# A change to a kernel

A Trainium2 kernel in Tile. Each change is traced through the code before it is run; then its result is given, and at the end why.

## The kernel

This version passes the check below. Parts that the changes do not touch are left out, as marked.

~~~python
import math
from contextlib import ExitStack
import numpy as np
import concourse.bass as bass
from concourse import mybir
from concourse._compat import with_exitstack
F32 = mybir.dt.float32
AF = mybir.ActivationFunctionType
ALU = mybir.AluOpType
AX = mybir.AxisListType
PSUM = bass.MemoryType.PSUM
DRAM = bass.MemoryType.DRAM
NOSYNC = mybir.DependencyInfo(mybir.DependencyClass.NoSync, mybir.DependencyReason.DATA)
P = 128
N = 256
NPIX = N * N
NCH = NPIX // 512
NH, HD = 4, 32
KS = 7
HC = P // 2
LN_EPS = 1e-5
LN_EXP = "natural_log_exp_and_others"
EXP_TANH = "exp_and_others"
SIGMOID = "sigmoid_and_others"
class Kernel:
    def __init__(self, tc, ins, out):
        self.tc, self.nc, self.out = tc, tc.nc, out
        self.i = ins
        self.last = {}
    def chain(self, key, ins):
        prev = self.last.get(key)
        if prev is not None:
            self.tc.add_manual_dep(ins.ins, prev, NOSYNC, reason=key)
        self.last[key] = ins.ins.name
        return ins
    def act(self, out, in_, func, bias=0.0, scale=1.0, **kw):
        return self.nc.scalar.activation(out, in_, func, bias=bias, scale=scale, **kw)
    def table(self, name, key="table"):
        return self.chain(key, self.nc.scalar.preload_act_table_set(name))
    def mm(self, out, lhsT, rhs, start=True, stop=True):
        return self.nc.tensor.matmul(out, lhsT, rhs, start=start, stop=stop)
    def column(self, pool, src, name):
        t = pool.tile([src.shape[0], 1], F32, name=name)
        self.nc.sync.dma_start(t, src.rearrange("(c o) -> c o", o=1))
        return t
    def load(self, pool, src, name):
        t = pool.tile(list(src.shape), F32, name=name)
        self.nc.sync.dma_start(t, src)
        return t
    def group_affine(self, pool, psum, stats, group, tag, whole=False):
        nc = self.nc
        mv = pool.tile([P, 2], F32, name=f"mv{tag}")
        nc.vector.bn_aggr(mv, stats)
        pm = psum.tile([P, 2], F32, name=f"pm{tag}", tag="gn")
        self.mm(pm[:, 0:1], group, mv[:, 0:1])
        mg = pool.tile([P, 1], F32, name=f"mg{tag}")
        nc.vector.tensor_copy(mg, pm[:, 0:1])
        d = pool.tile([P, 1], F32, name=f"gd{tag}")
        nc.vector.tensor_sub(d, mv[:, 0:1], mg)
        v = pool.tile([P, 1], F32, name=f"gv{tag}")
        nc.vector.scalar_tensor_tensor(v, d, d, mv[:, 1:2], ALU.mult, ALU.add)
        pv = psum.tile([P, 2], F32, name=f"pv{tag}", tag="gn")
        self.mm(pv[:, 0:1], group, v)
        sd = pool.tile([P, 1], F32, name=f"sd{tag}")
        self.chain("table", self.act(sd, pv[:, 0:1], AF.Sqrt, bias=self.eps))
        ab = pool.tile([P, 2], F32, name=f"ab{tag}")
        nc.vector.reciprocal(ab[:, 0:1], sd)
        nc.vector.scalar_tensor_tensor(ab[:, 1:2], mg, -1.0, ab[:, 0:1], ALU.mult, ALU.mult)
        if whole:
            return ab, mg, sd
        return ab
    def centering(self, pool, psum, ab, tag):
        lc = pool.tile([P, P], F32, name=f"lc{tag}")
        self.nc.vector.tensor_scalar_mul(lc, self.cmat, ab[:, 0:1])
        pc = psum.tile([P, 2], F32, name=f"pc{tag}", tag="gn")
        self.mm(pc[:, 0:1], self.cmat, ab[:, 1:2])
        cb = pool.tile([P, 1], F32, name=f"cb{tag}")
        self.nc.vector.tensor_copy(cb, pc[:, 0:1])
        return lc, cb
    def layer_norm(self, out, src, lc, cb, work, psum, key):
        nc = self.nc
        n = src.shape[-1]
        zc = psum.tile([P, n], F32, name="zc", tag="zc")
        self.mm(zc, lc, src)
        sq = work.tile([P, n], F32, name="sq", tag="sq")
        self.act(sq, zc, AF.Square, bias=cb)
        var = psum.tile([P, n], F32, name="var", tag="var")
        self.mm(var, self.omat, sq)
        rs = work.tile([P, n], F32, name="rs", tag="rs")
        self.chain(key, self.act(rs, var, AF.Ln, bias=self.eps))
        self.chain(key, self.act(rs, rs, AF.Exp, scale=-0.5))
        nc.vector.scalar_tensor_tensor(out, zc, cb, rs, ALU.add, ALU.mult)
    def constants(self, pool):
        nc = self.nc
        self.ident = self.load(pool, self.i["c_ident"], "ident")
        self.cmat = self.load(pool, self.i["c_center"], "cmat")
        self.omat = self.load(pool, self.i["c_mean"], "omat")
        self.g4 = self.load(pool, self.i["c_group4"], "g4")
        self.eps = pool.tile([P, 1], F32, name="eps")
        nc.vector.memset(self.eps, LN_EPS)
        self.eps8 = pool.tile([P, 1], F32, name="eps8")
        nc.vector.memset(self.eps8, 1e-8)
        self.zero = pool.tile([P, 1], F32, name="zero")
        nc.vector.memset(self.zero, 0.0)
        self.one = pool.tile([P, 1], F32, name="one")
        nc.vector.memset(self.one, 1.0)
    def transpose_in(self, xT, stats):
        nc, tc = self.nc, self.tc
        x = self.i["x"].rearrange("b h w c -> (b h w) c")
        with ExitStack() as c:
            io = c.enter_context(tc.tile_pool(name="p0", bufs=3))
            ps = c.enter_context(tc.tile_pool(name="p0s", bufs=3, space=PSUM))
            for b in range(NPIX // 1024):
                xin = io.tile([P, 8, P], F32, name="xin")
                nc.sync.dma_start(xin, x[b * 1024:(b + 1) * 1024].rearrange("(p t) c -> p t c", t=8))
                xo = io.tile([P, P, 8], F32, name="xo")
                pt = ps.tile([P, 8, P], F32, name="pt")
                for t in range(8):
                    nc.tensor.transpose(pt[:, t, :], xin[:, t, :], self.ident)
                for h in range(2):
                    o, i = xo[:, :, 4 * h:4 * h + 4], pt[:, 4 * h:4 * h + 4, :].rearrange("c t p -> c p t")
                    if h:
                        nc.scalar.copy(o, i)
                    else:
                        nc.vector.tensor_copy(o, i)
                xf = xo.rearrange("c p t -> c (p t)")
                for h in range(2):
                    nc.vector.bn_stats(stats[:, 2 * b + h, :], xf[:, h * 512:(h + 1) * 512])
                nc.gpsimd.dma_start(xT[:, b * 1024:(b + 1) * 1024], xf)
    def attention(self, xT, x1T, znT, biasD, stats0, stats1):
        nc, tc, I = self.nc, self.tc, self.i
        with ExitStack() as c:
            wp = c.enter_context(tc.tile_pool(name="aw", bufs=1))
            with ExitStack() as c1:
                ps0 = c1.enter_context(tc.tile_pool(name="awp", bufs=2, space=PSUM))
                ab = self.group_affine(wp, ps0, stats0, self.g4, "0")
                lc, cb = self.centering(wp, ps0, ab, "0")
                lns = self.column(wp, I["L0_conv_ln_scale"], "lns")
                lnb = self.column(wp, I["L0_conv_ln_bias"], "lnb")
                w, wb, raws = {}, {}, {}
                self.lnb = lnb
                for nm, f in (("q", -1.0 / math.sqrt(HD)), ("k", 1.0), ("v", 1.0), ("g", 1.0), ("b", -1.0)):
                    raw = raws[nm] = self.load(wp, I["L0_conv_W" + nm], "raw" + nm)
                    m = raw.shape[1]
                    pb = ps0.tile([P, 2], F32, name="pb" + nm, tag="gn")
                    self.mm(pb[:m, 0:1], raw, lnb)
                    wb[nm] = wp.tile([m, 1], F32, name="wb" + nm)
                    nc.vector.tensor_scalar_mul(wb[nm], pb[:m, 0:1], 0.5 if nm == "g" else f)
                    w[nm] = wp.tile([P, m], F32, name="w" + nm)
                    nc.vector.tensor_scalar(w[nm], raw, lns, f, ALU.mult, ALU.mult)
                wb["gn"] = wp.tile([P, 1], F32, name="wbgn")
                nc.vector.tensor_scalar_mul(wb["gn"], wb["g"], -2.0)
                vbl = wp.tile([P, P], F32, name="vbl")
                nc.vector.tensor_copy(vbl, lnb.to_broadcast([P, P]))
                pvb = ps0.tile([P, P], F32, name="pvb")
                self.mm(pvb, vbl, raws["v"])
                vb = wp.tile([P, P], F32, name="vb")
                nc.vector.tensor_copy(vb, pvb)
                wo = {"f": self.load(wp, I["L0_conv_Wo"], "wo"), "h": wp.tile([P, P], F32, name="woh")}
                nc.vector.tensor_scalar_mul(wo["h"], wo["f"], 0.5)
            with ExitStack() as c1:
                io = c1.enter_context(tc.tile_pool(name="a1", bufs=3))
                work = c1.enter_context(tc.tile_pool(name="a1w", bufs=3))
                ps = c1.enter_context(tc.tile_pool(name="a1s", bufs=2, space=PSUM))
                self.table(LN_EXP)
                for b in range(NPIX // 1024):
                    xin = io.tile([P, 1024], F32, name="xin")
                    nc.sync.dma_start(xin, xT[:, b * 1024:(b + 1) * 1024])
                    zn = io.tile([P, 1024], F32, name="zn")
                    bi = io.tile([NH, 1024], F32, name="bi")
                    for h in range(2):
                        s = slice(h * 512, (h + 1) * 512)
                        self.layer_norm(zn[:, s], xin[:, s], lc, cb, work, ps, "table")
                        pb = ps.tile([NH, 512], F32, name="pbias")
                        self.mm(pb, w["b"], zn[:, s])
                        nc.vector.tensor_scalar_add(bi[:, s], pb, wb["b"])
                    nc.gpsimd.dma_start(znT[:, b * 1024:(b + 1) * 1024], zn)
                    nc.gpsimd.dma_start(biasD[:, b * 1024:(b + 1) * 1024], bi)
            flag = self.bounded(wp, raws, w, wb)
            self.last = {}
            with tc.If(flag > 0) as small:
                self.attend_bounded(xT, x1T, znT, biasD, w, wb, vb, wo, stats1)
            self.last = {}
            with small.Else():
                self.attend_any(xT, x1T, znT, biasD, w, wb, wo, stats1)
            self.last = {}
    def bounded(self, wp, raws, w, wb):
        nc, tc = self.nc, self.tc
        V = nc.vector
        with ExitStack() as c:
            sp = c.enter_context(tc.tile_pool(name="bd", bufs=1))
            ps = c.enter_context(tc.tile_pool(name="bdp", bufs=1, space=PSUM))
            m32 = self.load(sp, self.i["c_block32"], "m32")
            wide = sp.tile([P, P], F32, name="wide")
            V.tensor_copy(wide.rearrange("c (h d) -> c h d", h=NH), w["b"].unsqueeze(2).to_broadcast([P, NH, HD]))
            bcol = {}
            sums = sp.tile([P, 8], F32, name="sums")
            junk = sp.tile([P, P], F32, name="junk")
            gram = {}
            for nm, t in (("q", w["q"]), ("k", w["k"]), ("g", w["g"]), ("b", wide)):
                pg = ps.tile([P, P], F32, name="gram" + nm)
                self.mm(pg, t, t)
                gram[nm] = sp.tile([P, P], F32, name="gr" + nm)
                V.tensor_copy(gram[nm], pg)
            V.tensor_tensor(junk, gram["q"], gram["k"], ALU.mult)
            V.tensor_tensor(junk, junk, m32, ALU.mult)
            V.tensor_reduce(sums[:, 0:1], junk, AX.X, ALU.add)
            for n, nm in ((1, "q"), (2, "k"), (5, "g"), (6, "b")):
                j2 = sp.tile([P, P], F32, name="j" + nm)
                V.tensor_tensor(j2, gram[nm], self.ident, ALU.mult)
                V.tensor_reduce(sums[:, n:n + 1], j2, AX.X, ALU.add)
            V.tensor_tensor(sums[:, 3:4], wb["q"], wb["q"], ALU.mult)
            V.tensor_tensor(sums[:, 4:5], wb["k"], wb["k"], ALU.mult)
            pb = ps.tile([P, 2], F32, name="pbw")
            rawb = sp.tile([P, P], F32, name="rawb")
            V.tensor_copy(rawb.rearrange("c (h d) -> c h d", h=NH), raws["b"].unsqueeze(2).to_broadcast([P, NH, HD]))
            self.mm(pb[:, 0:1], rawb, self.lnb)
            cst = sp.tile([P, 2], F32, name="cst")
            V.tensor_copy(cst[:, 0:1], pb[:, 0:1])
            V.tensor_copy(cst[:, 1:2], wb["g"])
            c2 = sp.tile([P, 2], F32, name="c2")
            V.tensor_tensor(c2, cst, cst, ALU.mult)
            ph = ps.tile([P, 5], F32, name="phs")
            self.mm(ph, m32, sums[:, 0:5])
            hs = sp.tile([P, 5], F32, name="hs5")
            V.tensor_copy(hs, ph)
            t = sp.tile([P, 8], F32, name="terms")
            V.tensor_scalar_mul(t[:, 0:1], hs[:, 0:1], float(P * P))
            V.tensor_tensor(t[:, 1:2], hs[:, 1:2], hs[:, 4:5], ALU.mult)
            V.tensor_tensor(t[:, 2:3], hs[:, 2:3], hs[:, 3:4], ALU.mult)
            V.tensor_scalar_mul(t[:, 1:3], t[:, 1:3], float(P))
            V.tensor_tensor(t[:, 3:4], hs[:, 3:4], hs[:, 4:5], ALU.mult)
            V.tensor_scalar_mul(t[:, 4:6], sums[:, 5:7], float(P))
            V.tensor_copy(t[:, 6:8], c2)
            self.chain("table", self.act(t, t, AF.Sqrt))
            tot = sp.tile([P, 1], F32, name="tot")
            V.tensor_reduce(tot, t, AX.X, ALU.add)
            pt = ps.tile([1, P], F32, name="ptot")
            nc.tensor.transpose(pt, tot, self.ident)
            top = sp.tile([1, 2], F32, name="top")
            V.tensor_reduce(top[:, 0:1], pt, AX.X, ALU.max)
            V.tensor_scalar(top[:, 1:2], top[:, 0:1], 30.0, 0.0, ALU.is_lt, ALU.add)
            fl = wp.tile([1, 1], mybir.dt.int32, name="flag")
            V.tensor_copy(fl, top[:, 1:2])
            return nc.values_load(fl[0:1, 0:1])
    def attend_bounded(self, xT, x1T, znT, biasD, w, wb, vb, wo, stats1):
        nc, tc = self.nc, self.tc
        V = nc.vector
        with ExitStack() as c:
            cp = c.enter_context(tc.tile_pool(name="f0", bufs=1))
            tab = nc.scalar.preload_act_table_set(LN_EXP)
            def act(*a, **k):
                ins = self.act(*a, **k)
                tc.add_manual_dep(ins.ins, tab.ins.name, NOSYNC, reason="table")
                return ins
            ones = cp.tile([P, HD], F32, name="ones")
            V.memset(ones, 1.0)
            bT = cp.tile([P, NH, 2, N], F32, name="bT")
            with ExitStack() as c1:
                bp = c1.enter_context(tc.tile_pool(name="f1", bufs=1))
                ps = c1.enter_context(tc.tile_pool(name="f1s", bufs=2, space=PSUM))
                bias = bp.tile([P, 2, NH, N], F32, name="bias")
                for jc in range(2):
                    nc.sync.dma_start(bias[:, jc], biasD.rearrange("h (j k) -> j h k", k=N)[jc * P:(jc + 1) * P])
                for h in range(NH):
                    pt = ps.tile([P, 2, 2, P], F32, name="pbt")
# ... lines 267 to 270 left out
            io = c.enter_context(tc.tile_pool(name="f2", bufs=2))
            pj = c.enter_context(tc.tile_pool(name="f3", bufs=3))
            hp = c.enter_context(tc.tile_pool(name="f4", bufs=2))
            ps = c.enter_context(tc.tile_pool(name="f5", bufs=2, space=PSUM))
# ... lines 275 to 278 left out
            def chunk(rp):
                m = rp // 2
                if m not in loaded:
                    cols = slice(m * 1024, m * 1024 + 1024)
                    zn = io.tile([P, 1024], F32, name="zn2")
                    nc.sync.dma_start(zn, znT[:, cols])
                    xr = io.tile([P, 1024], F32, name="xr", bufs=3)
                    nc.sync.dma_start(xr, xT[:, cols])
                    loaded[m] = zn, xr
                s = slice((rp % 2) * 512, (rp % 2) * 512 + 512)
                return tuple(x[:, s] for x in loaded[m])
            def project(rp, nm):
# ... lines 291 to 293 left out
                o = pj.tile([P, 4, P] if nm == "v" else [P, 512], F32, name="t" + nm)
                if nm == "v":
                    pv = ps.tile([P, 4, P], F32, name="ppv", tag="pj")
# ... lines 297 to 299 left out
                else:
                    pp = ps.tile([P, 512], F32, name="pp" + nm, tag="pj")
# ... lines 302 to 307 left out
            def score(i):
                if i >= N:
                    return
                q, k, r = t[i // 2, "q"], t[i // 2, "k"], i % 2
                sc = [ps.tile([P, 2, 2, N], F32, name="sc", tag="sc") for _ in range(2)]
                for kc in range(2):
                    for h in range(NH):
                        hs = slice(h * HD, (h + 1) * HD)
                        mm(sc[h // 2][:, h % 2, kc, :], k[hs, r * N + kc * P:r * N + (kc + 1) * P],
                                q[hs, r * N:(r + 1) * N])
                for p2 in range(2):
                    e[i, p2] = sc[p2]
            def exponent(i, p2):
                if i >= N:
                    return
                x = hp.tile([P, 2, 2, N], F32, name="e", bufs=7)
                tt(x, e[i, p2], bT[:, 2 * p2:2 * p2 + 2], ALU.add)
                act_t(x, x, AF.Exp, scale=-1.0)
                e[i, p2] = x
            def values(i):
                v, r = t[i // 2, "v"], i % 2
                nd[i] = ps.tile([P, 2, N], F32, name="nd", tag="nd")
# ... lines 330 to 335 left out
                d = dn[i] = hp.tile([P, N], F32, name="dn")
# ... lines 337 to 339 left out
            def divide(i):
                if i < 0:
                    return
                if i % 2 == 0:
                    og[i // 2] = pj.tile([P, 512], F32, name="og")
                rows = slice((i % 2) * N, (i % 2 + 1) * N)
                tt(og[i // 2][:, rows], nd[i][:, 0, :], dn[i], ALU.mult)
            def output(rp):
# ... lines 348 to 350 left out
                if rp % 2 == 0:
                    x1s[rp // 2] = io.tile([P, 1024], F32, name="x1")
                x1 = x1s[rp // 2]
                s = slice((rp % 2) * 512, (rp % 2) * 512 + 512)
                px = ps.tile([P, 512], F32, name="px", tag="pj")
# ... lines 356 to 380 left out
    def attend_any(self, xT, x1T, znT, biasD, w, wb, wo, stats1):
        nc, tc = self.nc, self.tc
        with ExitStack() as c:
            cp = c.enter_context(tc.tile_pool(name="g0", bufs=1))
            bias = cp.tile([P, 2, NH, N], F32, name="bias")
            for jc in range(2):
                nc.sync.dma_start(bias[:, jc], biasD.rearrange("h (j k) -> j h k", k=N)[jc * P:(jc + 1) * P])
            io = c.enter_context(tc.tile_pool(name="a2", bufs=2))
            pj = c.enter_context(tc.tile_pool(name="a2w", bufs=2))
            hp = c.enter_context(tc.tile_pool(name="a2h", bufs=4))
            ps = c.enter_context(tc.tile_pool(name="a2s", bufs=2, space=PSUM))
            with tc.For_i(0, N // 2) as rp:
                zn = io.tile([P, 512], F32, name="zn2")
                nc.sync.dma_start(zn, znT[:, bass.ds(rp * 512, 512)])
                xr = io.tile([P, 512], F32, name="xr")
                nc.sync.dma_start(xr, xT[:, bass.ds(rp * 512, 512)])
                x1 = io.tile([P, 512], F32, name="x1")
                self.attend(rp, zn, xr, x1, w, wb, wo["h"], bias, pj, hp, ps, stats1)
                nc.sync.dma_start(x1T[:, bass.ds(rp * 512, 512)], x1)
    def attend(self, rp, zn, xr, x1, w, wb, wo, bias, pj, hp, ps, stats1):
        nc = self.nc
        z = zn
        proj = {}
        for nm in ("q", "k", "g"):
            pp = ps.tile([P, 512], F32, name="pp" + nm, tag="pj")
            self.mm(pp, w[nm], z)
            t = pj.tile([P, 512], F32, name="t" + nm)
            if nm == "q":
                self.act(t, pp, AF.Identity, bias=wb["q"])
            elif nm == "k":
                nc.vector.tensor_scalar_add(t, pp, wb["k"])
            else:
                self.act(t, pp, AF.Tanh, bias=wb["g"], scale=0.5)
                nc.vector.tensor_scalar_add(t, t, 1.0)
            proj[nm] = t
        pv = ps.tile([P, 4, P], F32, name="ppv", tag="pj")
        for ch in range(4):
            self.mm(pv[:, ch, :], z[:, ch * P:(ch + 1) * P], w["v"])
        v = pj.tile([P, 4, P], F32, name="tv")
        nc.scalar.copy(v, pv)
        q, k = proj["q"], proj["k"]
        po = ps.tile([P, 2, N], F32, name="po", tag="po", bufs=1)
        for r in range(2):
            for h in range(NH):
                hs = slice(h * HD, (h + 1) * HD)
                sc = ps.tile([P, 2, N], F32, name="sc", tag="sc", bufs=3)
                for jc in range(2):
                    c0 = r * N + jc * P
                    self.mm(sc[:, jc, :], q[hs, c0:c0 + P], k[hs, r * N:(r + 1) * N])
                st = hp.tile([P, 2, N], F32, name="st")
                nc.vector.tensor_tensor(st, sc, bias[:, :, h, :], ALU.add)
                nm = hp.tile([P, 2], F32, name="nm")
                nc.vector.tensor_reduce(nm, st, AX.X, ALU.min)
                su = hp.tile([P, 2], F32, name="su")
                for jc in range(2):
                    self.act(st[:, jc, :], st[:, jc, :], AF.Exp, bias=nm[:, jc:jc + 1], scale=-1.0,
                             accum_out=su[:, jc:jc + 1])
                nc.vector.reciprocal(su, su)
                dg = hp.tile([P, 2, P], F32, name="dg")
                for jc in range(2):
                    nc.vector.tensor_scalar_mul(dg[:, jc, :], self.ident, su[:, jc:jc + 1])
                pe = ps.tile([P, 2, N], F32, name="pe", tag="pe")
# ... lines 443 to 445 left out
                at = hp.tile([P, 2, N], F32, name="at")
                if h % 2:
                    nc.scalar.copy(at, pe)
                else:
                    nc.vector.tensor_copy(at, pe)
                for kc in range(2):
                    self.mm(po[hs, r, :], v[:, 2 * r + kc, hs], at[:, kc, :], start=kc == 0, stop=kc == 1)
        og = pj.tile([P, 512], F32, name="og")
        nc.vector.scalar_tensor_tensor(og, po.rearrange("c r j -> c (r j)"), wb["v"], proj["g"], ALU.add, ALU.mult)
        px = ps.tile([P, 512], F32, name="px", tag="pj")
        self.mm(px, wo, og)
        nc.vector.tensor_tensor(x1, px, xr, ALU.add)
        nc.vector.bn_stats(stats1[:, bass.ds(rp, 1), :].rearrange("p a b -> p (a b)"), x1)
    def spectra(self, HD_, name):
        nc, tc, I = self.nc, self.tc, self.i
        with ExitStack() as c:
            sp = c.enter_context(tc.tile_pool(name=name, bufs=1))
            ps = c.enter_context(tc.tile_pool(name=name + "s", bufs=2, space=PSUM))
            tu = self.load(sp, I["c_rows"], "tu")
            H = sp.tile([46, N, HC], F32, name="H")
            for n, (re, im) in enumerate((("A_real", "A_imag"), ("B_real", "B_imag"))):
                kr, ki = (I["L1_conv_" + x].rearrange("c p q -> p c q") for x in (re, im))
                ka = sp.tile([3 * KS, HC, 2 * KS], F32, name=f"ka{n}")
                nc.vector.memset(ka, 0.0)
                for p0, q0, src in ((0, 0, kr), (0, KS, ki), (KS, 0, ki), (2 * KS, KS, kr)):
                    nc.sync.dma_start(ka[p0:p0 + KS, :, q0:q0 + KS], src)
                o = 32 * n
                for c0 in range(0, HC, 4):
                    ph = ps.tile([P, 4, N], F32, name="ph", tag=f"ph{n}")
                    for cc in range(4):
                        self.mm(ph[o:o + 2 * KS, cc, :], ka[:, c0 + cc, :], tu)
                    dst = H[o:o + 2 * KS, :, c0:c0 + 4].rearrange("q u c -> q c u")
                    if n:
                        nc.scalar.copy(dst, ph[o:o + 2 * KS])
                    else:
                        nc.vector.tensor_copy(dst, ph[o:o + 2 * KS])
                nc.sync.dma_start(HD_[n], H[o:o + 2 * KS])
    def recurrence(self, x1T, x2T, HD_, stats1, stats2):
        nc, tc, I = self.nc, self.tc, self.i
        V = nc.vector
        MUL, ADD, SUB, MAX = ALU.mult, ALU.add, ALU.subtract, ALU.max
        NB = N // 4
        with ExitStack() as c:
            wp = c.enter_context(tc.tile_pool(name="rw", bufs=1))
            ev = wp.tile([P, 2 * N], F32, name="ev")
            for o in range(0, P, 32):
                nc.sync.dma_start(ev[o:o + 2 * KS], I["c_cols"])
            negid = wp.tile([P, P], F32, name="negid")
            V.tensor_scalar_mul(negid, self.ident, -1.0)
            l95 = wp.tile([P, 1], F32, name="l95")
            V.memset(l95, math.log(0.95))
            gw, gb = {}, {}
            with tc.tile_pool(name="rwp", bufs=2, space=PSUM) as ps0:
                ab = self.group_affine(wp, ps0, stats1, self.g4, "1")
                abc = wp.tile([P, 2, 2], F32, name="abc")
                for half in range(2):
                    for ri in range(2):
                        nc.sync.dma_start(abc[half * HC:(half + 1) * HC, ri, :], ab[ri * HC:(ri + 1) * HC, :])
                for g, add in (("f", 2.0), ("i", 0.0), ("d", 0.0)):
                    raw = self.load(wp, I["L1_conv_W" + g], "rw" + g)
                    bv = I["L1_conv_b" + g].rearrange("(r c) -> c r", c=HC)
                    b0 = wp.tile([P, 2], F32, name="rb" + g)
                    pb = ps0.tile([P, 2], F32, name="rpb" + g, tag="gn")
                    for half in range(2):
                        hs = slice(half * HC, (half + 1) * HC)
                        with nc.allow_non_contiguous_dma("a bias vector"):
                            nc.sync.dma_start(b0[hs, :], bv)
                        for ri in range(2):
                            self.mm(pb[hs, ri:ri + 1], raw[:, ri * HC:(ri + 1) * HC], ab[:, 1:2])
                    gb[g] = wp.tile([P, 2], F32, name="gb" + g)
                    V.scalar_tensor_tensor(gb[g], b0, add, pb, ADD, ADD)
                    gw[g] = wp.tile([P, P], F32, name="gw" + g)
                    V.tensor_scalar_mul(gw[g], raw, ab[:, 0:1])
                gbn = wp.tile([P, 2], F32, name="gbn")
                V.tensor_scalar_mul(gbn, gb["d"], -1.0)
            io = c.enter_context(tc.tile_pool(name="r1", bufs=2))
            tp = c.enter_context(tc.tile_pool(name="r1t", bufs=2))
            ps = c.enter_context(tc.tile_pool(name="r1s", bufs=2, space=PSUM))
            wide = lambda n, bufs=None: tp.tile([P, 2, 512], F32, name=n, bufs=bufs)
            thin = lambda n, bufs=None: tp.tile([P, 512], F32, name=n, tag=n.rstrip("0123456789"), bufs=bufs)
            both = lambda t: t.unsqueeze(1).to_broadcast([P, 2, 512])
            ch = lambda ins: self.chain("table", ins)
            D = [{} for _ in range(NB)]
            def tt(out, a, b_, op):
                V.tensor_tensor(out, a, b_, op)
                return out
            def stt(out, a, s, b_, op0, op1):
                V.scalar_tensor_tensor(out, a, s, b_, op0, op1)
                return out
            def square(name, a):
                t = thin(name, 3)
                self.act(t, a, AF.Square)
                return t
            def total(pairs, name, n=1):
                z = ps.tile([P, n, 512], F32, name=name, tag="y" if n == 2 else "s", bufs=1 if n == 2 else 2)
                for i, terms in enumerate(pairs):
                    for k, (m, t) in enumerate(terms):
                        self.mm(z[:, i], m, t, start=k == 0, stop=k == len(terms) - 1)
                return z
            def load(b):
                d = D[b]
                xf = d["xf"] = io.tile([P, 1024], F32, name="xf", bufs=3)
                nc.sync.dma_start(xf, x1T[:, b * 1024:(b + 1) * 1024])
                xc = d["xc"] = io.tile([P, 2, 512], F32, name="xc")
                for half in range(2):
                    src = x1T[:, b * 1024 + half * 512:b * 1024 + (half + 1) * 512]
                    nc.sync.dma_start(xc[half * HC:(half + 1) * HC], src.rearrange("(r c) n -> c r n", c=HC))
                hs = d["hs"] = io.tile([P, 2, HC], F32, name="hs")
                for n in range(2):
                    for r in range(2):
                        o = 64 * n + 32 * r
                        nc.sync.dma_start(hs[o:o + 2 * KS], HD_[n, :, b * 4 + r:b * 4 + 4:2, :])
            def gate(b, g):
                z = ps.tile([P, 2, 512], F32, name="z" + g, tag="z")
                for ri in range(2):
                    for half in range(2):
                        self.mm(z[half * HC:(half + 1) * HC, ri, :], gw[g][:, ri * HC:(ri + 1) * HC],
                                D[b]["xf"][:, half * 512:(half + 1) * 512])
                return z
            def spectrum(b, n, name):
                z = ps.tile([P, 2, 2, N], F32, name=name, tag="z")
                for r in range(2):
                    o = slice(64 * n + 32 * r, 64 * n + 32 * r + 2 * KS)
                    self.mm(z[:, r].rearrange("p i v -> p (i v)"), D[b]["hs"][o].rearrange("q h c -> q (h c)"), ev[o])
                return z
# ... lines 571 to 591 left out
            def gates(b):
# ... lines 593 to 601 left out
                A = d["A"] = wide("A")
# ... lines 603 to 628 left out
            def powers(b):
                d = D[b]
                tr, dn, u = d["t"], d["d"], d["t"]
                for n in (2, 4, 8, 16):
                    t2 = square(f"tq{n}", tr)
                    tr = stt(thin(f"tr{n}", 4), dn, -2.0, t2, MUL, ADD)
                    if n < 16:
                        dn = square(f"dn{n}", dn)
                        u = tt(thin(f"u{n}", 3), u, tr, MUL)
                w2 = tt(thin("w2"), u, d["t"], MUL)
                d["w2"] = tt(w2, w2, tr, SUB)
                d["g"] = stt(thin("g"), w2, 0.5, u, MUL, SUB)
            def product(b):
                d = D[b]
                p = [tt(wide(f"y{i}", 1), d["A"], both(d["v"][:, i]), MUL) for i in range(2)]
                d["av"] = total([[(self.ident, p[0][:, 0]), (negid, p[1][:, 1])],
                                 [(self.ident, p[0][:, 1]), (self.ident, p[1][:, 0])]], "av", 2)
            def inverse(b):
                d = D[b]
                ch(self.act(d["D"], d["D"], AF.Ln))
                ch(self.act(d["D"], d["D"], AF.Exp, scale=-1.0))
            def output(b):
# ... lines 651 to 657 left out
                po = ps.tile([P, 2, 512], F32, name="po", tag="y", bufs=1)
# ... lines 659 to 666 left out
                x2 = io.tile([P, 1024], F32, name="x2")
# ... lines 668 to 688 left out
    def triangle(self, x2T, x3T, leftD, rightD, gateD, prodD, stats2, stats3):
        nc, tc, I = self.nc, self.tc, self.i
        with ExitStack() as c:
            wp = c.enter_context(tc.tile_pool(name="tw", bufs=1))
            w, wb = {}, {}
            with tc.tile_pool(name="twp", bufs=2, space=PSUM) as ps0:
# ... lines 695 to 702 left out
                for nm, m, c0, sc, bb, f in (("pl", "p", 0, lnw, lnb, 1.0), ("pr", "p", P, lnw, lnb, 1.0),
# ... lines 704 to 706 left out
                    pb = ps0.tile([P, 2], F32, name="tpb" + nm, tag="gn")
                    self.mm(pb[:, 0:1], rw, bb)
                    wb[nm] = wp.tile([P, 1], F32, name="twb" + nm)
                    nc.vector.tensor_scalar_mul(wb[nm], pb[:, 0:1], f)
                    w[nm] = wp.tile([P, P], F32, name="tw" + nm)
                    nc.vector.tensor_scalar_mul(w[nm], rw, sc)
            with ExitStack() as c1:
                io = c1.enter_context(tc.tile_pool(name="t1", bufs=2))
                work = c1.enter_context(tc.tile_pool(name="t1w", bufs=3))
                ps = c1.enter_context(tc.tile_pool(name="t1s", bufs=2, space=PSUM))
                for b in range(NPIX // 1024):
                    cols = slice(b * 1024, (b + 1) * 1024)
                    xin = io.tile([P, 1024], F32, name="xin")
                    nc.sync.dma_start(xin, x2T[:, cols])
                    zn = work.tile([P, 1024], F32, name="zn")
                    outs = {nm: io.tile([P, 1024], F32, name="t" + nm) for nm in ("l", "r", "e")}
# ... lines 723 to 727 left out
                    for h in range(2):
                        s = slice(h * 512, (h + 1) * 512)
                        for nm in ("l", "r"):
                            pg = ps.tile([P, 512], F32, name="pg", tag="pg")
                            self.mm(pg, w["g" + nm], zn[:, s])
                            sg = work.tile([P, 512], F32, name="sg")
                            self.chain("table", self.act(sg, pg, AF.Tanh, bias=wb["g" + nm], scale=0.5))
                            nc.vector.tensor_scalar(sg, sg, 0.5, 0.5, ALU.mult, ALU.add)
                            pp = ps.tile([P, 512], F32, name="pp", tag="pp")
                            self.mm(pp, w["p" + nm], zn[:, s])
                            nc.vector.scalar_tensor_tensor(outs[nm][:, s], pp, wb["p" + nm], sg, ALU.add, ALU.mult)
                        pg = ps.tile([P, 512], F32, name="pge", tag="pg")
# ... lines 740 to 743 left out
            with ExitStack() as c1:
                io = c1.enter_context(tc.tile_pool(name="t2", bufs=3))
                ps = c1.enter_context(tc.tile_pool(name="t2s", bufs=2, space=PSUM))
                for d in range(P):
                    lr = io.tile([P, 2, 2, N], F32, name="lr")
                    rk = []
                    for n, src in enumerate((leftD, rightD)):
                        nc.sync.dma_start(lr[:, n], src[d].rearrange("(p a k) -> p a k", p=P, a=2))
                        pt = ps.tile([P, 2, 2, P], F32, name=f"pt{n}", tag=f"pt{n}")
# ... lines 753 to 755 left out
                        t = io.tile([P, 2, 2, P] if n == 0 else [P, 2, P, 2], F32, name=f"k{n}")
# ... lines 757 to 762 left out
                    po = ps.tile([P, 2, N], F32, name="po")
# ... lines 764 to 767 left out
                    o = io.tile([P, 2, N], F32, name="o")
                    self.act(o, po, AF.Copy, scale=1.0 / N)
                    nc.gpsimd.dma_start(prodD[d].rearrange("(p a j) -> p a j", p=P, a=2), o)
            with ExitStack() as c1:
                io = c1.enter_context(tc.tile_pool(name="t3", bufs=3))
                work = c1.enter_context(tc.tile_pool(name="t3w", bufs=3))
                ps = c1.enter_context(tc.tile_pool(name="t3s", bufs=2, space=PSUM))
                self.table(LN_EXP)
                for b in range(NPIX // 1024):
                    cols = slice(b * 1024, (b + 1) * 1024)
                    pr, ga, xin = (io.tile([P, 1024], F32, name=n) for n in ("pr", "ga", "xin"))
# ... lines 779 to 781 left out
                    x3 = io.tile([P, 1024], F32, name="x3")
                    for h in range(2):
                        s = slice(h * 512, (h + 1) * 512)
                        on = work.tile([P, 512], F32, name="on")
                        self.layer_norm(on, pr[:, s], self.cmat, self.zero, work, ps, "table")
                        py = ps.tile([P, 512], F32, name="py")
                        self.mm(py, w["o"], on)
                        y = work.tile([P, 512], F32, name="y")
# ... lines 790 to 794 left out
    def convolution(self, x3T, stats3):
        nc, tc, I = self.nc, self.tc, self.i
        V, G = nc.vector, nc.gpsimd
        MUL, ADD, SUB = ALU.mult, ALU.add, ALU.subtract
        out = self.out.rearrange("b h (p t) c -> (b h) p (t c)", t=2)
        ROWS, W = 16, N + 2
        with ExitStack() as c:
            wp = c.enter_context(tc.tile_pool(name="cw", bufs=1))
            U = wp.tile([P, 6, 3, P], F32, name="U")
            bw = wp.tile([P, 1], F32, name="bw")
            with ExitStack() as c0:
                ps0 = c0.enter_context(tc.tile_pool(name="cwp", bufs=2, space=PSUM))
                wt = c0.enter_context(tc.tile_pool(name="cwt", bufs=1))
# ... lines 808 to 810 left out
                kw = wt.tile([P, 3, 3, P], F32, name="kw")
                for t in range(9):
                    pk = ps0.tile([P, P], F32, name="cpk")
# ... lines 814 to 816 left out
                h = wt.tile([P, 3, P], F32, name="h")
                e = wt.tile([P, 3, P], F32, name="e")
# ... lines 819 to 832 left out
                pb = ps0.tile([P, 2], F32, name="cpb", tag="gn")
                self.mm(pb[:, 0:1], wd, bv)
                V.tensor_tensor(bw, pb[:, 0:1], mg, ADD)
                dg = wt.tile([P, P], F32, name="dg3")
# ... lines 837 to 839 left out
            io = c.enter_context(tc.tile_pool(name="c1", bufs=2))
            tp = c.enter_context(tc.tile_pool(name="c2", bufs=1))
            yp = c.enter_context(tc.tile_pool(name="c3", bufs=2))
            pm = c.enter_context(tc.tile_pool(name="c1m", bufs=1, space=PSUM))
            ps = c.enter_context(tc.tile_pool(name="c1s", bufs=2, space=PSUM))
            NB = N // ROWS
            xps, vs, tmp, late = {}, {}, {}, []
            def normalise(blk):
# ... lines 848 to 851 left out
                xr = io.tile([P, ROWS + 2, N], F32, name="xr", bufs=1)
                xp = xps[blk] = io.tile([P, ROWS + 4, W], F32, name="xp")
# ... lines 854 to 864 left out
            def transform(blk, part):
# ... lines 866 to 870 left out
                T = lambda n: tp.tile([P, 4, W], F32, name=n)
                if part == 0:
                    v = vs[blk] = io.tile([P, 6, 4, W], F32, name="v")
# ... lines 874 to 890 left out
            def store(row, y):
                pt = ps.tile([P, 2, 2, P], F32, name="pt")
                yt = y.rearrange("c (g p t) -> c g t p", g=2, t=2)
                for g in range(2):
                    for t in range(2):
                        nc.tensor.transpose(pt[:, g, t, :], yt[:, g, t, :], self.ident)
                o = yp.tile([P, 2, 2 * P], F32, name="o", bufs=4)
                nc.scalar.copy(o, pt.rearrange("p g t c -> p g (t c)"))
                nc.sync.dma_start(out[row:row + 5:4].rearrange("g p c -> p g c"), o)
            def products(blk, half):
                v, m = vs[blk], {}
                for i in (1, 2, 3, 4, 0, 5):
                    m[i] = pm.tile([P, 2, N], F32, name=f"m{i}")
                    for dx in range(3):
                        self.mm(m[i], U[:, i, dx, :], v[:, i, 2 * half:2 * half + 2, dx:dx + N],
                                start=dx == 0, stop=dx == 2)
                    if late:
                        store(*late.pop(0))
                return {i: t.rearrange("c g w -> c (g w)") for i, t in m.items()}
            def rows(blk, half, m):
                Y = lambda n: yp.tile([P, 512], F32, name=n)
                m2, m4, p_, q_, r_, s_ = (Y(n) for n in ("m2s", "m4s", "p", "q", "r", "s"))
                nc.scalar.copy(m2, m[2])
                V.scalar_tensor_tensor(p_, m[1], bw, m2, ADD, ADD)
                V.scalar_tensor_tensor(q_, m[1], bw, m2, ADD, SUB)
                nc.scalar.copy(m4, m[4])
                V.tensor_tensor(r_, m[3], m4, ADD)
                V.tensor_tensor(s_, m[3], m4, SUB)
# ... lines 919 to 925 left out
                for k in (1, 2, 0, 3):
                    late.append((blk * ROWS + 8 * half + k, y[k]))
            normalise(0)
            normalise(1)
            transform(0, 0)
            transform(0, 1)
            for blk in range(NB):
                for half in range(2):
                    m = products(blk, half)
# ... lines 935 to 939 left out
    def run(self, ctx):
        nc, tc = self.nc, self.tc
        const = ctx.enter_context(tc.tile_pool(name="const", bufs=1))
        dram = ctx.enter_context(tc.tile_pool(name="dram", bufs=1, space=DRAM))
        image = lambda n: dram.tile([P, NPIX], F32, name=n)
        self.constants(const)
        stats = {n: const.tile([P, NCH, 6], F32, name="stats" + n) for n in "0123"}
        xT, x1T, x2T, x3T, znT = (image(n) for n in ("xT", "x1T", "x2T", "x3T", "znT"))
        biasD = dram.tile([NH, NPIX], F32, name="biasD")
        HD_ = dram.tile([2, 2 * KS, N, HC], F32, name="HD")
        leftD, rightD, gateD, prodD = (image(n) for n in ("leftD", "rightD", "gateD", "prodD"))
        self.transpose_in(xT, stats["0"])
        self.spectra(HD_, "sp")
        self.attention(xT, x1T, znT, biasD, stats["0"], stats["1"])
        self.recurrence(x1T, x2T, HD_, stats["1"], stats["2"])
        self.triangle(x2T, x3T, leftD, rightD, gateD, prodD, stats["2"], stats["3"])
        self.convolution(x3T, stats["3"])
@with_exitstack
def tile_kernel(ctx: ExitStack, tc, ins, out):
    Kernel(tc, ins, out).run(ctx)
def constants():
    f = np.float32
    eye = np.eye(P)
    c = np.arange(P)
    g4 = (c[:, None] // 4 == c[None, :] // 4) / 4.0
    ang = 2 * np.pi * ((np.arange(KS)[:, None] + (N - KS) // 2) * np.arange(N)[None, :] % N) / N
    co, si = np.cos(ang), np.sin(ang)
    rows = np.concatenate([co, si, -si], 0)
    cols = np.concatenate([np.concatenate([co, -si], 1), np.concatenate([si, co], 1)], 0)
    a = {"c_ident": eye, "c_center": eye - 1.0 / P, "c_mean": np.full((P, P), 1.0 / P), "c_group4": g4,
         "c_rows": rows, "c_cols": cols,
         "c_block32": c[:, None] // HD == c[None, :] // HD}
    return {k: np.ascontiguousarray(v.astype(f)) for k, v in a.items()}
_RENAMED = {"L2_conv_p_in_w": "L2_p_in", "L2_conv_g_in_w": "L2_g_in", "L2_conv_p_out_w": "L2_p_out",
            "L2_conv_g_out_w": "L2_g_out", "L3_conv_kernel": "L3_kernel"}
def arrays_of(inputs):
    arrays = constants()
    for name, a in inputs.items():
        a = np.asarray(a)
        if name in _RENAMED:
            if name == "L3_conv_kernel":
                a = a.reshape(9, P, P).transpose(2, 0, 1)
            else:
                a = a.T
            name = _RENAMED[name]
        arrays[name] = np.ascontiguousarray(a)
    return arrays
def kernel(**inputs):
    import concourse.bacc as bacc
    import concourse.tile as tile
    from concourse.bass_utils import run_bass_kernel_spmd
    nc = bacc.Bacc("TRN2", target_bir_lowering=False, num_devices=1)
    arrays = arrays_of(inputs)
    aps = {n: nc.dram_tensor(f"in_{n}_dram", a.shape, mybir.dt.from_np(a.dtype), kind="ExternalInput").ap()
           for n, a in arrays.items()}
    out = nc.dram_tensor("out_0_dram", (1, N, N, P), F32, kind="ExternalOutput").ap()
    with tile.TileContext(nc) as tc:
        tile_kernel(tc, aps, out)
    r = run_bass_kernel_spmd(nc, [{f"in_{n}_dram": a for n, a in arrays.items()}], core_ids=[0])
    return r.results[0]["out_0_dram"]
~~~

## The check

Each version is built for the chip and then run in the instruction-level simulator with its race detector on. The run must end, and the outputs must be finite and agree with the reference within bounds. A version can fail by a data race, a semaphore race, a deadlock, NaN or inf, wrong values, a read of memory that it has not written, or a refusal by the build. The simulator fills memory that was never written with NaN and refuses most reads of bytes that still belong to an earlier tile. Tile gives a tile its slot at its first write; tiles of one tag take their slots in the order in which the code first writes them, while other ready work may be reordered; a deadlock over slots is found when the kernel is built.

## Change 1, to the kernel above

~~~diff
--- before.py
+++ after.py
@@ -104,13 +104,34 @@
         nc.vector.memset(self.zero, 0.0)
         self.one = pool.tile([P, 1], F32, name="one")
         nc.vector.memset(self.one, 1.0)
-    def transpose_in(self, xT, stats):
-        nc, tc = self.nc, self.tc
-        x = self.i["x"].rearrange("b h w c -> (b h w) c")
+    def transpose_in(self, xT, HD_, stats):
+        nc, tc, I = self.nc, self.tc, self.i
+        x = I["x"].rearrange("b h w c -> (b h w) c")
         with ExitStack() as c:
+            sp = c.enter_context(tc.tile_pool(name="sp", bufs=1))
             io = c.enter_context(tc.tile_pool(name="p0", bufs=3))
-            ps = c.enter_context(tc.tile_pool(name="p0s", bufs=3, space=PSUM))
-            for b in range(NPIX // 1024):
+            ps = c.enter_context(tc.tile_pool(name="p0s", bufs=2, space=PSUM))
+            tu = self.load(sp, I["c_rows"], "tu")
+            H = sp.tile([46, N, HC], F32, name="H")
+            ka = []
+            for n, (re, im) in enumerate((("A_real", "A_imag"), ("B_real", "B_imag"))):
+                kr, ki = (I["L1_conv_" + y].rearrange("c p q -> p c q") for y in (re, im))
+                k = sp.tile([3 * KS, HC, 2 * KS], F32, name=f"ka{n}")
+                nc.vector.memset(k, 0.0)
+                for p0, q0, src in ((0, 0, kr), (0, KS, ki), (KS, 0, ki), (2 * KS, KS, kr)):
+                    nc.scalar.dma_start(k[p0:p0 + KS, :, q0:q0 + KS], src)
+                ka.append(k)
+            def spectrum(g):
+                n, c0 = divmod(4 * g, HC)
+                o = 32 * n
+                ph = ps.tile([P, 4, N], F32, name="ph")
+                for cc in range(4):
+                    self.mm(ph[o:o + 2 * KS, cc, :], ka[n][:, c0 + cc, :], tu)
+                nc.scalar.copy(H[o:o + 2 * KS, :, c0:c0 + 4].rearrange("q u c -> q c u"), ph[o:o + 2 * KS])
+                if c0 + 4 == HC:
+                    nc.sync.dma_start(HD_[n], H[o:o + 2 * KS])
+            NB = NPIX // 1024
+            for b in range(NB):
                 xin = io.tile([P, 8, P], F32, name="xin")
                 nc.sync.dma_start(xin, x[b * 1024:(b + 1) * 1024].rearrange("(p t) c -> p t c", t=8))
                 xo = io.tile([P, P, 8], F32, name="xo")
@@ -127,6 +148,10 @@
                 for h in range(2):
                     nc.vector.bn_stats(stats[:, 2 * b + h, :], xf[:, h * 512:(h + 1) * 512])
                 nc.gpsimd.dma_start(xT[:, b * 1024:(b + 1) * 1024], xf)
+                if 8 <= b < 56:
+                    g = b - 8
+                    if g % 3 < 2:
+                        spectrum(g // 3 * 2 + g % 3)
     def attention(self, xT, x1T, znT, biasD, stats0, stats1):
         nc, tc, I = self.nc, self.tc, self.i
         with ExitStack() as c:
@@ -162,20 +187,43 @@
                 io = c1.enter_context(tc.tile_pool(name="a1", bufs=3))
                 work = c1.enter_context(tc.tile_pool(name="a1w", bufs=3))
                 ps = c1.enter_context(tc.tile_pool(name="a1s", bufs=2, space=PSUM))
+                wbb = wp.tile([P, 1], F32, name="wbb4")
+                nc.vector.memset(wbb, 0.0)
+                for k in range(4):
+                    nc.vector.tensor_copy(wbb[32 * k:32 * k + NH], wb["b"])
+                wb32 = wp.tile([P, 32], F32, name="wb32")
+                nc.vector.memset(wb32, 0.0)
+                nc.vector.tensor_copy(wb32[:, :NH], w["b"])
                 self.table(LN_EXP)
-                for b in range(NPIX // 1024):
-                    xin = io.tile([P, 1024], F32, name="xin")
-                    nc.sync.dma_start(xin, xT[:, b * 1024:(b + 1) * 1024])
-                    zn = io.tile([P, 1024], F32, name="zn")
-                    bi = io.tile([NH, 1024], F32, name="bi")
+                ch = lambda ins: self.chain("table", ins)
+                for b in range(NPIX // 2048):
+                    zn = io.tile([P, 2048], F32, name="zn")
+                    xin = io.tile([P, 2048], F32, name="xin")
+                    nc.sync.dma_start(xin, xT[:, b * 2048:(b + 1) * 2048])
                     for h in range(2):
-                        s = slice(h * 512, (h + 1) * 512)
-                        self.layer_norm(zn[:, s], xin[:, s], lc, cb, work, ps, "table")
-                        pb = ps.tile([NH, 512], F32, name="pbias")
-                        self.mm(pb, w["b"], zn[:, s])
-                        nc.vector.tensor_scalar_add(bi[:, s], pb, wb["b"])
-                    nc.gpsimd.dma_start(znT[:, b * 1024:(b + 1) * 1024], zn)
-                    nc.gpsimd.dma_start(biasD[:, b * 1024:(b + 1) * 1024], bi)
+                        zc = ps.tile([P, 2, 512], F32, name="zc")
+                        var = ps.tile([P, 2, 512], F32, name="var", bufs=1)
+                        sq = work.tile([P, 2, 512], F32, name="sq")
+                        rs = work.tile([P, 2, 512], F32, name="rs")
+                        for k in range(2):
+                            s = h * 1024 + k * 512
+                            self.mm(zc[:, k], lc, xin[:, s:s + 512])
+                        self.act(sq, zc, AF.Square, bias=cb)
+                        for k in range(2):
+                            self.mm(var[:, k], self.omat, sq[:, k])
+                        ch(self.act(rs, var, AF.Ln, bias=self.eps))
+                        ch(self.act(rs, rs, AF.Exp, scale=-0.5))
+                        nc.vector.scalar_tensor_tensor(zn[:, h * 1024:(h + 1) * 1024], zc.rearrange("p k n -> p (k n)"), cb,
+                                                       rs.rearrange("p k n -> p (k n)"), ALU.add, ALU.mult)
+                    pb = ps.tile([P, 512], F32, name="pbias")
+                    for k in range(4):
+                        self.mm(pb[32 * k:32 * k + 32], wb32, zn[:, k * 512:(k + 1) * 512])
+                    bi = io.tile([P, 512], F32, name="bi")
+                    nc.vector.tensor_scalar_add(bi, pb, wbb)
+                    nc.gpsimd.dma_start(znT[:, b * 2048:(b + 1) * 2048], zn)
+                    for k in range(4):
+                        s = b * 2048 + k * 512
+                        nc.gpsimd.dma_start(biasD[:, s:s + 512], bi[32 * k:32 * k + NH])
             flag = self.bounded(wp, raws, w, wb)
             self.last = {}
             with tc.If(flag > 0) as small:
@@ -456,30 +504,6 @@
         self.mm(px, wo, og)
         nc.vector.tensor_tensor(x1, px, xr, ALU.add)
         nc.vector.bn_stats(stats1[:, bass.ds(rp, 1), :].rearrange("p a b -> p (a b)"), x1)
-    def spectra(self, HD_, name):
-        nc, tc, I = self.nc, self.tc, self.i
-        with ExitStack() as c:
-            sp = c.enter_context(tc.tile_pool(name=name, bufs=1))
-            ps = c.enter_context(tc.tile_pool(name=name + "s", bufs=2, space=PSUM))
-            tu = self.load(sp, I["c_rows"], "tu")
-            H = sp.tile([46, N, HC], F32, name="H")
-            for n, (re, im) in enumerate((("A_real", "A_imag"), ("B_real", "B_imag"))):
-                kr, ki = (I["L1_conv_" + x].rearrange("c p q -> p c q") for x in (re, im))
-                ka = sp.tile([3 * KS, HC, 2 * KS], F32, name=f"ka{n}")
-                nc.vector.memset(ka, 0.0)
-                for p0, q0, src in ((0, 0, kr), (0, KS, ki), (KS, 0, ki), (2 * KS, KS, kr)):
-                    nc.sync.dma_start(ka[p0:p0 + KS, :, q0:q0 + KS], src)
-                o = 32 * n
-                for c0 in range(0, HC, 4):
-                    ph = ps.tile([P, 4, N], F32, name="ph", tag=f"ph{n}")
-                    for cc in range(4):
-                        self.mm(ph[o:o + 2 * KS, cc, :], ka[:, c0 + cc, :], tu)
-                    dst = H[o:o + 2 * KS, :, c0:c0 + 4].rearrange("q u c -> q c u")
-                    if n:
-                        nc.scalar.copy(dst, ph[o:o + 2 * KS])
-                    else:
-                        nc.vector.tensor_copy(dst, ph[o:o + 2 * KS])
-                nc.sync.dma_start(HD_[n], H[o:o + 2 * KS])
     def recurrence(self, x1T, x2T, HD_, stats1, stats2):
         nc, tc, I = self.nc, self.tc, self.i
         V = nc.vector
@@ -948,8 +972,7 @@
         biasD = dram.tile([NH, NPIX], F32, name="biasD")
         HD_ = dram.tile([2, 2 * KS, N, HC], F32, name="HD")
         leftD, rightD, gateD, prodD = (image(n) for n in ("leftD", "rightD", "gateD", "prodD"))
-        self.transpose_in(xT, stats["0"])
-        self.spectra(HD_, "sp")
+        self.transpose_in(xT, HD_, stats["0"])
         self.attention(xT, x1T, znT, biasD, stats["0"], stats["1"])
         self.recurrence(x1T, x2T, HD_, stats["1"], stats["2"])
         self.triangle(x2T, x3T, leftD, rightD, gateD, prodD, stats["2"], stats["3"])
~~~

### Trace

1. Hunks in the diff's order.
- `transpose_in` head: takes `HD_`; new SBUF pool `sp` (`tu`, `H`, `ka0`, `ka1`); PSUM pool `p0s` goes from 3 to 2 bufs and gains tag `ph`; the `ka` loads move to `nc.scalar.dma_start`; `spectrum(g)` writes `ph`, `H`, `HD_[n]`.
- Loop tail: `spectrum` is called for `8 <= b < 56`, two trips of three.
- `attention`: new `wbb` [128,1] and `wb32` [128,32] in `wp`; blocks of 2048 pixels; inlined layer norm with `zc`, `var` (bufs=1), `sq`, `rs` of [128,2,512]; `pbias` [128,512] in four partition groups; `bi` [128,512]; four stores to `biasD`.
- `spectra` is removed.
- `run`: the call is changed.

2. Does PSUM hold `p0s`? `pt` [128,8,128] fp32 is 4096 B per partition, 2 banks, times 2 bufs is 4. `ph` [128,4,256] is 4096 B, 2 banks, times 2 is 4. The sum is 8 of 8, and `sp` and `p0` are SBUF pools. Each `pt` and `ph` is released by copies that need only their own matmuls and a destination. `xo` frees after `bn_stats` and its store, and `H` is one tile. No slot cycle forms.

3. SBUF in this phase. `H` is 256·64·4 = 64 KiB, each `ka` 64·14·4 = 3584 B, `tu` 1 KiB, `xin` and `xo` 24 KiB together, `const` about 14 KiB. That is near 110 KiB, far below about 208 KiB.

4. Does the schedule cover all 32 groups once? With `g = b - 8` and argument `g // 3 * 2 + g % 3`:
- b=8 gives 0, b=9 gives 1, b=10 is skipped, b=11 gives 2.
- b=30 (g=22) gives 15; b=31 is skipped; b=32 (g=24) gives 16.
- b=54 (g=46) gives 31; b=55 (g=47) is skipped.

`divmod(4 * g, HC)`: argument 15 gives n=0, c0=60; 16 gives n=1, c0=0; 31 gives n=1, c0=60. The test `c0 + 4 == HC` fires at 15 and at 31, each after the last copy into that half of `H`. All 64 channels of partitions 0:14 and 32:46 are written before `dma_start(HD_[n], H[o:o + 2 * KS])` reads them, so both halves of `HD_` are filled before `recurrence`.

5. The matmuls into `ph`. `ka[n][:, c0 + cc, :]` is K=21, M=14, and `tu` is [21,256]. Output cc lies at bytes 1024·cc, so cc 0,1 share one bank and cc 2,3 the other, each with `start=True`. The Trainium skill, "PSUM — Partial Sum Buffer", states that a first matmul clears the written-bits of its bank and quadrant but not the data. Nothing accumulates here, so cc=0's values survive cc=1. All four use row tile 0, so the warning about different row tiles in one bank does not apply. The copy reads `ph[o:o + 2 * KS]`, exactly the 14 partitions written, into the same partitions of `H`.

6. The `ka` loads. `nc.vector.memset(k, 0.0)` covers the whole tile; four DMAs then write disjoint blocks (0:7, 0:7), (0:7, 7:14), (7:14, 0:7), (14:21, 7:14). Tile tracks the write-after-write from the memset and the later matmul read on tile `k`. The copies are plain fp32 without cast, with 7-element contiguous runs, at most 64 runs per partition, a legal load for the ACT queue. Their neighbours on ScalarE are the `pt` copies, on which neither the memset nor the loads depend. The removed `spectra` held no manual dependency or chain entry, only pool scopes.

7. PSUM in `a1s`. `zc` 2 banks × 2 = 4, `var` 2 banks × 1 = 2, `pbias` 1 bank × 2 = 2, total 8. `awp` is closed before this block. Can `var` with one slot deadlock? `var` of h=1 needs the slot that `act(rs, var, AF.Ln)` of h=0 frees. That Ln needs an `rs` slot (3 bufs) and its predecessors in the "table" chain, all earlier in program order. The chain runs Sqrt, table load, Ln, Exp, Ln, Exp, forward only. SBUF is 48 KiB for `zn` and `xin`, 6 for `bi`, 24 for `sq` and `rs`, small against the limit.

8. Layer-norm indices. b=0, h=0: s = 0, 512 fill `zc[:, 0]`, `zc[:, 1]`, one bank of 512 columns each. h=1: s = 1024, 1536. `zn[:, h * 1024:(h + 1) * 1024]` takes the flattened `(k n)` order, which is the pixel order. b=31 reads columns 63488:65536, ending at `NPIX`. The final `scalar_tensor_tensor` has one PSUM tensor (`zc`), one SBUF tensor (`rs`) and the pointer `cb`, within the limit of one PSUM tensor input. ScalarE's read of `zc` precedes VectorE's through `sq`, `var` and `rs`, so the two engines never meet on those banks.

9. Are the `wbb` copies legal? `tensor_copy(wbb[32 * k:32 * k + NH], wb["b"])` reads partitions 0:4 and writes 0:4, 32:36, 64:68, 96:100. `wb["b"]` is [m,1] with m=4, as the old `pb` [NH,512] shows. The Trainium skill, "VectorE: DVE Perf Modes", models input and output start quadrants separately, and its refusal and hang cases concern two SBUF inputs that start apart. This copy has a single input and every output starts on a quadrant boundary. The memset writes all 128 partitions first, so `tensor_scalar_add(bi, pb, wbb)` finds no unwritten byte. `wb32` is likewise zeroed and then given `w["b"]` in columns 0:4.

10. The four matmuls into one `pbias` bank. Trip k writes `pb[32k:32k+32]` from `wb32` (K=128, M=32) and `zn[:, 512k:512k+512]`. The Trainium skill, "TensorE: Matmul & The Clock Gate", gives the column tile as the output's start partition, at 0, 32, 64 or 96. Each `start=True` clears only its own quadrant, and these are column tiles of one row tile. Together they write all 128 partitions, so the whole-tile read is covered; rows 4:32 of each quadrant are zeros.

11. Bias layout. Partition 32k+j of `bi` holds head j for pixels b·2048+512k onward, plus `wb["b"][j]`. The store uses `s = b * 2048 + k * 512`: 0, 512, 1024, 1536 for b=0, and 65024:65536 for b=31, k=3. `biasD` [4, 65536] is written once everywhere with the former values. Readers in the partly left-out `attend_bounded` see unchanged layouts of `biasD` and `znT`.

12. Weighing. No fault was followed to a failure. Both PSUM pools land on exactly 8 banks, and all indices tile their ranges. The riskiest new access is the whole-tile read of `pb` with `wbb`, closed by the M=32 matmuls from `wb32` and by `nc.vector.memset(wbb, 0.0)`. The residual risk is a build refusal of the quadrant-shifting copies. The version is expected to pass.

Verdict before the run: it passes the check (chance of passing: 85 in 100).

### Result

The version passed the check. It also gave the right result on a Trainium2 chip.

## Why change 1 passed

A near version read memory that it had not written, or went out of bounds:

~~~text
RuntimeError: Attempt to read data for psum tensor pbias_1529 (id: 110) accessed memory that's potentially conflicting with
  - ph_732 (line 127, id: 47)
  - ph_1237 (line 127, id: 87)
~~~

From that version to this one:

~~~diff
--- before.py
+++ after.py
@@ -192,4 +192,7 @@
                 for k in range(4):
                     nc.vector.tensor_copy(wbb[32 * k:32 * k + NH], wb["b"])
+                wb32 = wp.tile([P, 32], F32, name="wb32")
+                nc.vector.memset(wb32, 0.0)
+                nc.vector.tensor_copy(wb32[:, :NH], w["b"])
                 self.table(LN_EXP)
                 ch = lambda ins: self.chain("table", ins)
@@ -215,7 +218,7 @@
                     pb = ps.tile([P, 512], F32, name="pbias")
                     for k in range(4):
-                        self.mm(pb[32 * k:32 * k + NH], w["b"], zn[:, k * 512:(k + 1) * 512])
+                        self.mm(pb[32 * k:32 * k + 32], wb32, zn[:, k * 512:(k + 1) * 512])
                     bi = io.tile([P, 512], F32, name="bi")
-                    nc.vector.tensor_scalar_add(bi[:P - 32 + NH], pb[:P - 32 + NH], wbb[:P - 32 + NH])
+                    nc.vector.tensor_scalar_add(bi, pb, wbb)
                     nc.gpsimd.dma_start(znT[:, b * 2048:(b + 1) * 2048], zn)
                     for k in range(4):
~~~

The weakest place is the bias projection in `attention`. One `pbias` tile of [128, 512] holds four groups of heads, at partitions 0, 32, 64 and 96, and a single VectorE add evacuates it. That add may read only partitions that this tile has written.

In the near version each matmul wrote `pb[32 * k:32 * k + NH]`, four partitions: 0:4, 32:36, 64:68 and 96:100, 16 in all. The add read `pb[:P - 32 + NH]`, partitions 0:100, so the 84 partitions in 4:32, 36:64 and 68:96 were read unwritten. The message names the read of `pbias_1529` and the earlier owners `ph_732` and `ph_1237`. By their line 127 in the message, these are `ph` tiles of `spectrum`, whose matmuls write partitions 0:14 or 32:46, overlapping 4:14 and 36:46. The deciding rule is the check's, and the message shows it: most reads of bytes still belonging to an earlier tile are refused, this one among them.

The passing version zeroes `wb32`, copies `w["b"]` into its first four columns, and runs `self.mm(pb[32 * k:32 * k + 32], wb32, ...)`. With M=32, four trips write all 128 partitions before `tensor_scalar_add(bi, pb, wbb)`.

The stores take only `bi[32 * k:32 * k + NH]`, so the stale lanes of the near version would likely not have reached `biasD` on a chip (not run).

The trace in hindsight. Step 10 decided it: four matmuls of M=32 from `wb32` cover the 128 partitions that the add reads, with step 9 covering `wbb` by its memset. Step 12 named this access as the riskiest, and the near version failed there. The result settles the open doubt about the copies from partitions 0:4 into other quadrants: they build, and the chip run gave the right result. It also settles that both PSUM pools fit at 8 banks. Step 9 inferred m=4 for `wb["b"]` from the old `pb` shape, and step 11 leaned on the partly left-out `attend_bounded` only for unchanged layouts.

To carry over. When several narrow matmul outputs are packed into one PSUM tile at partition offsets and evacuated by one wide instruction, list the partitions written and the partitions read, and check that the gaps between the groups are written under that tile.
